# Expert feed-forward rebuilt from dense evaluation of all experts to routed per-expert queues in DRAM with run-time tile selection

A Trainium2 kernel in Tile, reviewed for correctness before it was run.

## The reference

~~~python
import numpy as np
import jax
import jax.numpy as jnp
def _softmax(x, axis=-1):
    return jax.nn.softmax(x, axis=axis)
def _gelu(x):
    return jax.nn.gelu(x, approximate=True)
def _silu(x):
    return jax.nn.silu(x)
def _sigmoid(x):
    return jax.nn.sigmoid(x)
def _layernorm(x, axis=-1, eps=1e-05):
    m = jnp.mean(x, axis=axis, keepdims=True)
    v = jnp.var(x, axis=axis, keepdims=True)
    return (x - m) / jnp.sqrt(v + eps)
def _scatter_add(tgt, idx, src, axis=0):
    return tgt.at[idx].add(src)
def _segment_sum(src, seg, n):
    return jax.ops.segment_sum(src, seg, n)
kernel_name = 'mk_gnn_ffn_d1_gnn_r16_0bcf02'
def setup_inputs(seed: int=0):
    np.random.seed(seed)
    _w = jnp.asarray
    def _rec_inputs():
        import jax
        import jax.numpy as jnp
        _gk = jax.random.key(seed)
        x = -0.0002117 + 1 * jax.random.normal(jax.random.fold_in(_gk, 1), (6250, 256), jnp.float32)
        _s = jax.random.randint(jax.random.fold_in(_gk, 2), (50000,), 0, 6250, jnp.int32)
        _d = jax.random.randint(jax.random.fold_in(_gk, 3), (50000,), 0, 6250, jnp.int32)
        _loop = jnp.arange(6250, dtype=jnp.int32)
        src = jnp.concatenate([_s, _d, _loop])
        dst = jnp.concatenate([_d, _s, _loop])
        _o = jnp.argsort(dst, stable=True)
        src = src[_o]
        dst = dst[_o]
        return (x, src, dst)
    x, src, dst = _rec_inputs()
    def _L0_gnn_setup():
        import jax, jax.numpy as jnp
        import numpy as np
        N_NODES = 6250
        N_EDGES = 100000
        IN_FEATS = 256
        OUT_FEATS = 256
        key = jax.random.key(seed)
        k1, k2, k3, k4, k5, k6 = jax.random.split(key, 6)
        h = jax.random.normal(k1, (N_NODES, IN_FEATS), dtype=jnp.float32)
        norm = jax.random.uniform(k2, (N_NODES, 1), dtype=jnp.float32)
        W = jax.random.normal(k3, (OUT_FEATS, IN_FEATS), dtype=jnp.float32) * (1.0 / np.sqrt(IN_FEATS))
        b = jax.random.normal(k4, (OUT_FEATS,), dtype=jnp.float32) * 0.01
        src = jax.random.randint(k5, (N_EDGES,), 0, N_NODES, dtype=jnp.int32)
        dst = jax.random.randint(k6, (N_EDGES,), 0, N_NODES, dtype=jnp.int32)
        return {'h': h, 'norm': norm, 'W': W, 'b': b, 'src': src, 'dst': dst}
    _L0_gnn_all = _L0_gnn_setup()
    _L0_gnn_in = {k: v for k, v in _L0_gnn_all.items() if k in ('W', 'b')}
    del _L0_gnn_all
    def _L0_ffn_setup():
        import jax, jax.numpy as jnp
        import numpy as np
        B, S, D, H, E, K = (8, 512, 256, 1024, 8, 2)
        key = jax.random.key(seed)
        ks = jax.random.split(key, 7)
        s_in = 1.0 / np.sqrt(D)
        s_hid = 1.0 / np.sqrt(H)
        return {'x': jax.random.normal(ks[0], (B, S, D), dtype=jnp.float32), 'Wg': jax.random.uniform(ks[1], (E, D), jnp.float32, -s_in, s_in), 'bg': jax.random.uniform(ks[2], (E,), jnp.float32, -s_in, s_in), 'W1': jax.random.uniform(ks[3], (E, H, D), jnp.float32, -s_in, s_in), 'b1': jax.random.uniform(ks[4], (E, H), jnp.float32, -s_in, s_in), 'W2': jax.random.uniform(ks[5], (E, D, H), jnp.float32, -s_hid, s_hid), 'b2': jax.random.uniform(ks[6], (E, D), jnp.float32, -s_hid, s_hid)}
    _L0_ffn_all = _L0_ffn_setup()
    _L0_ffn_in = {k: v for k, v in _L0_ffn_all.items() if k in ('Wg', 'bg', 'W1', 'b1', 'W2', 'b2')}
    del _L0_ffn_all
    return {'x': x, 'src': src, 'dst': dst, 'L0_gnn_W': _L0_gnn_in['W'], 'L0_gnn_b': _L0_gnn_in['b'], 'L0_ffn_Wg': _L0_ffn_in['Wg'], 'L0_ffn_bg': _L0_ffn_in['bg'], 'L0_ffn_W1': _L0_ffn_in['W1'], 'L0_ffn_b1': _L0_ffn_in['b1'], 'L0_ffn_W2': _L0_ffn_in['W2'], 'L0_ffn_b2': _L0_ffn_in['b2']}
def reference(x, src, dst, L0_gnn_W, L0_gnn_b, L0_ffn_Wg, L0_ffn_bg, L0_ffn_W1, L0_ffn_b1, L0_ffn_W2, L0_ffn_b2):
    import jax
    import jax.numpy as jnp
    def _L0_gnn_ref(h, norm, W, b, src, dst):
        import jax, jax.numpy as jnp
        import numpy as np
        N_NODES = 6250
        N_EDGES = 100000
        IN_FEATS = 256
        OUT_FEATS = 256
        x = h @ W.T + b
        x = norm * x
        msg = x[src]
        agg = jax.ops.segment_sum(msg, dst, num_segments=h.shape[0])
        return agg * norm
    def _L0_ffn_ref(x, Wg, bg, W1, b1, W2, b2):
        import jax, jax.numpy as jnp
        import numpy as np
        B, S, D, H, E, K = (8, 512, 256, 1024, 8, 2)
        gate_scores = jnp.einsum('bsd,ed->bse', x, Wg) + bg
        topk_scores, topk_idx = jax.lax.top_k(gate_scores, K)
        topk_probs = jax.nn.softmax(topk_scores, axis=-1)
        combine = jnp.sum(topk_probs[..., None] * jax.nn.one_hot(topk_idx, E, dtype=x.dtype), axis=-2)
        out = jnp.zeros_like(x)
        for e in range(E):
            h = jax.nn.relu(jnp.einsum('bsd,hd->bsh', x, W1[e]) + b1[e])
            y = jnp.einsum('bsh,dh->bsd', h, W2[e]) + b2[e]
            out = out + combine[..., e:e + 1] * y
        return out
    deg = jnp.maximum(jax.ops.segment_sum(jnp.ones(dst.shape, jnp.float32), dst, num_segments=6250), 1.0)
    deg_isqrt = deg ** (-0.5)
    x = x + _L0_gnn_ref(_layernorm(x, axis=-1), deg_isqrt[:, None], L0_gnn_W, L0_gnn_b, src, dst)
    x = x + _L0_ffn_ref(_layernorm(x, axis=-1)[None], L0_ffn_Wg, L0_ffn_bg, L0_ffn_W1, L0_ffn_b1, L0_ffn_W2, L0_ffn_b2)[0]
    return x
~~~

## The kernel before

This version passed the check below.

~~~python
from contextlib import ExitStack
import concourse.bass as bass
import concourse.tile as tile
from concourse import mybir
from concourse._compat import with_exitstack
F32 = mybir.dt.float32
BF16 = mybir.dt.bfloat16
I32 = mybir.dt.int32
U32 = mybir.dt.uint32
AF = mybir.ActivationFunctionType
OP = mybir.AluOpType
PSUM = bass.MemoryType.PSUM
DRAM = bass.MemoryType.DRAM
P = 128
N = 6250
NT = 49
NP = NT * P
LAST = N - (NT - 1) * P
D = 256
E = 106250
NC = 831
PADS = NC * P - E
NE = 8
H = 1024
HB = H // P
EPS = 1e-5
COPIES = 3
AHEAD = 12
HC = 16
@with_exitstack
def gnn_ffn(ctx: ExitStack, tc: tile.TileContext, x, srcT, dstT, gW, gb, Wg, bg, W1, b1, W2, b2, out):
    nc = tc.nc
    consts = ctx.enter_context(tc.tile_pool(name="consts", bufs=1))
    dram = ctx.enter_context(tc.tile_pool(name="dram", bufs=1, space=DRAM))
    table = dram.tile([NP, D], F32, name="table")
    sums = [dram.tile([NP + P, D], F32, name=f"sums{k}") for k in range(COPIES)]
    src = consts.tile([P, NC], I32, name="src")
    dst = consts.tile([P, NC], I32, name="dst")
    nc.sync.dma_start(dst, dstT)
    nc.sync.dma_start(src, srcT)
    jp = consts.tile([P, P], I32, name="jp")
    nc.gpsimd.iota(jp, pattern=[[1, P]], base=0, channel_multiplier=-1)
    col_i = consts.tile([P, P], I32, name="col_i")
    nc.gpsimd.iota(col_i, pattern=[[1, P]], base=0, channel_multiplier=0)
    spare_i = consts.tile([P, 1], I32, name="spare_i")
    nc.gpsimd.iota(spare_i, pattern=[[0, 1]], base=NP, channel_multiplier=1)
    ident = consts.tile([P, P], F32, name="ident")
    nc.vector.tensor_scalar(ident, jp, 0.0, None, op0=OP.is_equal)
    before = consts.tile([P, P], F32, name="before")
    nc.vector.tensor_scalar(before, jp, 0.0, None, op0=OP.is_lt)
    col_f = consts.tile([P, P], F32, name="col_f")
    nc.vector.tensor_copy(col_f, col_i)
    col_b = consts.tile([P, P], BF16, name="col_b")
    nc.vector.tensor_copy(col_b, col_i)
    spare = consts.tile([P, 1], F32, name="spare")
    nc.vector.tensor_copy(spare, spare_i)
    ones = consts.tile([1, P], F32, name="ones")
    nc.vector.memset(ones, 1.0)
    xr = consts.tile([P, NT, D], F32, name="xr")
    nc.vector.memset(xr[96:P, NT - 1, :], 0.0)
    for t in range(0, NT, 7):
        full = min(7, NT - 1 - t)
        nc.sync.dma_start(xr[:, t:t + full, :],
                          x[t * P:(t + full) * P, :].rearrange("(t p) d -> p t d", p=P))
    nc.sync.dma_start(xr[:LAST, NT - 1, :], x[(NT - 1) * P:N, :])
    gw = consts.tile([P, 2, D], F32, name="gw")
    nc.scalar.dma_start(gw, gW.rearrange("(k p) o -> p k o", p=P))
    gbs = consts.tile([1, D], F32, name="gbs")
    nc.scalar.dma_start(gbs, gb)
    wg = consts.tile([P, 2, NE], F32, name="wg")
    nc.scalar.dma_start(wg, Wg.rearrange("(k p) e -> p k e", p=P))
    bgs = consts.tile([P, NE], F32, name="bgs")
    nc.scalar.dma_start(bgs, bg.to_broadcast([P, NE]))
    b1s = consts.tile([P, NE * HB], F32, name="b1s")
    nc.scalar.dma_start(b1s, b1)
    b2s = consts.tile([NE, D], F32, name="b2s")
    nc.scalar.dma_start(b2s, b2)
    wts = ctx.enter_context(tc.tile_pool(name="wts", bufs=2))
    w1t, w2t = {}, {}
    def load_expert(e):
        w1t[e] = wts.tile([P, 2, H], F32, name="w1")
        nc.scalar.dma_start(w1t[e], W1[e].rearrange("(k p) h -> p k h", p=P))
        w2t[e] = wts.tile([P, HB, D], F32, name="w2")
        nc.scalar.dma_start(w2t[e], W2[e].rearrange("(k p) d -> p k d", p=P))
    load_expert(0)
    norm = consts.tile([P, NT], F32, name="norm")
    def rsqrt(pool, y, v, shape):
        r = pool.tile(shape, F32, name="rs")
        nc.scalar.activation(r, v, AF.Sqrt)
        nc.vector.reciprocal(y, r)
        s = pool.tile(shape, F32, name="rs2")
        nc.vector.tensor_mul(s, y, y)
        nc.vector.tensor_mul(s, s, v)
        nc.vector.tensor_scalar(s, s, -0.5, 1.5, op0=OP.mult, op1=OP.add)
        nc.vector.tensor_mul(y, y, s)
    def layernorm_stats(pool, tiles, n):
        mv = pool.tile([P, n, 2], F32, name="mv")
        for i, t in enumerate(tiles):
            st = pool.tile([P, 6], F32, name="st")
            nc.vector.bn_stats(st, xr[:, t, :])
            nc.vector.bn_aggr(mv[:, i, :], st)
        v = pool.tile([P, n], F32, name="v")
        nc.vector.tensor_scalar(v, mv[:, :, 1], EPS, None, op0=OP.add)
        rstd = pool.tile([P, n], F32, name="rstd")
        rsqrt(pool, rstd, v, [P, n])
        return mv, rstd
    def normalise(pool, t, i, mv, rstd):
        h = pool.tile([P, D], F32, name="h")
        nc.vector.tensor_scalar(h, xr[:, t, :], mv[:, i, 0:1], rstd[:, i:i + 1],
                                op0=OP.subtract, op1=OP.mult)
        return h
    with (tc.tile_pool(name="deg", bufs=2) as deg, tc.tile_pool(name="lin", bufs=2) as lin,
          tc.tile_pool(name="degp", bufs=1, space=PSUM) as degp,
          tc.tile_pool(name="linp", bufs=2, space=PSUM) as linp):
        zero = deg.tile([P, 10, D], F32, name="zero", bufs=1)
        nc.gpsimd.memset(zero, 0.0)
        for s in sums:
            for t in range(0, NT + 1, 10):
                nc.scalar.dma_start(s[t * P:(t + 10) * P, :].rearrange("(t p) d -> p t d", p=P), zero)
        part = deg.tile([P, NC], I32, name="part", bufs=1)
        hi = deg.tile([P, NC], BF16, name="hi", bufs=1)
        nc.vector.tensor_scalar(part, dst, 7, None, op0=OP.arith_shift_right)
        nc.vector.tensor_copy(hi, part)
        part2 = deg.tile([P, NC], I32, name="part2", bufs=1)
        lo = deg.tile([P, NC], BF16, name="lo", bufs=1)
        nc.vector.tensor_scalar(part2, dst, P - 1, None, op0=OP.bitwise_and)
        nc.vector.tensor_copy(lo, part2)
        count = degp.tile([P, NT], F32, name="count")
        for c0 in range(0, NC, HC):
            n = min(HC, NC - c0)
            ol = deg.tile([P, HC, P], BF16, name="ol")
            nc.vector.tensor_tensor(ol[:, :n, :], col_b[:, None, :].to_broadcast([P, n, P]),
                                    lo[:, c0:c0 + n].unsqueeze(2).to_broadcast([P, n, P]), op=OP.is_equal)
            oh = deg.tile([P, HC, NT], BF16, name="oh")
            nc.vector.tensor_tensor(oh[:, :n, :], col_b[:, None, :NT].to_broadcast([P, n, NT]),
                                    hi[:, c0:c0 + n].unsqueeze(2).to_broadcast([P, n, NT]), op=OP.is_equal)
            for i in range(n):
                nc.tensor.matmul(count, ol[:, i, :], oh[:, i, :], start=(c0 + i == 0), stop=(c0 + i == NC - 1))
        degs = deg.tile([P, NT], F32, name="degs", bufs=1)
        nc.vector.tensor_scalar(degs, count, 1.0, None, op0=OP.max)
        rsqrt(deg, norm, degs, [P, NT])
        for g in range(0, NT, 7):
            mv, rstd = layernorm_stats(lin, range(g, g + 7), 7)
            y = lin.tile([P, 7, D], F32, name="y")
            for i in range(7):
                h = normalise(lin, g + i, i, mv, rstd)
                pt = linp.tile([P, 2, P], F32, name="pt")
                for k in range(2):
                    nc.tensor.transpose(pt[:, k, :], h[:, k * P:(k + 1) * P], ident)
                hT = lin.tile([P, 2, P], F32, name="hT")
                nc.scalar.activation(hT, pt, AF.Copy)
                py = linp.tile([P, D], F32, name="py")
                nc.tensor.matmul(py, ones, gbs, start=True, stop=False)
                for k in range(2):
                    nc.tensor.matmul(py, hT[:, k, :], gw[:, k, :], start=False, stop=(k == 1))
                nc.scalar.activation(y[:, i, :], py, AF.Copy, scale=norm[:, g + i:g + i + 1])
            nc.sync.dma_start(table[g * P:(g + 7) * P, :].rearrange("(t p) d -> p t d", p=P), y)
    with (tc.tile_pool(name="edge", bufs=4) as edge,
          tc.tile_pool(name="edgep", bufs=3, space=PSUM) as edgep):
        dstf = edge.tile([P, NC], F32, name="dstf", bufs=1)
        nc.vector.tensor_copy(dstf, dst)
        rows, same, index = {}, {}, {}
        def gather(c):
            rows[c] = edge.tile([P, D], F32, name="rows", bufs=AHEAD + 4)
            nc.gpsimd.indirect_dma_start(
                out=rows[c], out_offset=None, in_=table[:, :],
                in_offset=bass.IndirectOffsetOnAxis(ap=src[:, c:c + 1], axis=0))
        def compare(c0, n):
            pd = edgep.tile([P, 4, P], F32, name="pd", bufs=2)
            for i in range(n):
                nc.tensor.transpose(pd[:, i, :], dstf[:, c0 + i:c0 + i + 1].to_broadcast([P, P]), ident)
            sm = edge.tile([P, 4, P], F32, name="sm")
            earlier = edge.tile([P, 4], F32, name="earlier")
            scr = edge.tile([P, P], F32, name="scr")
            for i in range(n):
                nc.vector.tensor_scalar(sm[:, i, :], pd[:, i, :], dstf[:, c0 + i:c0 + i + 1], None,
                                        op0=OP.is_equal)
                nc.vector.scalar_tensor_tensor(scr, sm[:, i, :], 1.0, before, op0=OP.mult, op1=OP.mult,
                                               accum_out=earlier[:, i:i + 1])
            first = edge.tile([P, 4], F32, name="first")
            nc.vector.tensor_scalar(first[:, :n], earlier[:, :n], 0.0, None, op0=OP.is_equal)
            away = edge.tile([P, 4], F32, name="away")
            nc.vector.tensor_scalar(away[:, :n], dstf[:, c0:c0 + n], spare, None, op0=OP.subtract)
            nc.vector.tensor_mul(away[:, :n], away[:, :n], first[:, :n])
            ix = edge.tile([P, 4], I32, name="ix")
            nc.vector.tensor_scalar(ix[:, :n], away[:, :n], spare, None, op0=OP.add)
            for i in range(n):
                same[c0 + i] = sm[:, i, :]
                index[c0 + i] = ix[:, i:i + 1]
        def scatter(c):
            ps = edgep.tile([P, D], F32, name="ps")
            nc.tensor.matmul(ps, same.pop(c), rows.pop(c), start=True, stop=True)
            o = edge.tile([P, D], F32, name="o", bufs=8)
            nc.scalar.activation(o, ps, AF.Copy)
            nc.gpsimd.indirect_dma_start(
                out=sums[c % COPIES][:, :],
                out_offset=bass.IndirectOffsetOnAxis(ap=index.pop(c), axis=0),
                in_=o, in_offset=None, compute_op=OP.add)
        for c in range(AHEAD):
            gather(c)
        compare(0, 4)
        for c in range(NC):
            if c % 4 == 0 and c + 4 < NC:
                compare(c + 4, min(4, NC - c - 4))
            if c + AHEAD < NC:
                gather(c + AHEAD)
            scatter(c)
    big = ctx.enter_context(tc.tile_pool(name="big", bufs=1))
    work = ctx.enter_context(tc.tile_pool(name="work", bufs=2))
    ffnp = ctx.enter_context(tc.tile_pool(name="ffnp", bufs=2, space=PSUM))
    xT = big.tile([P, 2, NP], F32, name="xT")
    comb = big.tile([P, NT, NE], F32, name="comb")
    groups = [range(g, min(g + 4, NT)) for g in range(0, NT, 4)]
    def mix(tiles):
        n, t0 = len(tiles), tiles[0]
        for u in range(0, n, 2):
            m = min(2, n - u)
            ag = [work.tile([P, 2, D], F32, name=f"ag{k}") for k in range(COPIES)]
            for k in range(COPIES):
                nc.sync.dma_start(ag[k][:, :m, :], sums[k][(t0 + u) * P:(t0 + u + m) * P, :]
                                  .rearrange("(t p) d -> p t d", p=P))
            for k in range(1, COPIES):
                nc.vector.tensor_add(ag[0][:, :m, :], ag[0][:, :m, :], ag[k][:, :m, :])
            for i in range(m):
                t = t0 + u + i
                nc.vector.scalar_tensor_tensor(xr[:, t, :], ag[0][:, i, :], norm[:, t:t + 1], xr[:, t, :],
                                               op0=OP.mult, op1=OP.add)
        mv, rstd = layernorm_stats(work, tiles, n)
        sc = work.tile([P, n, NE], F32, name="sc")
        for i, t in enumerate(tiles):
            h = normalise(work, t, i, mv, rstd)
            pt = ffnp.tile([P, 2, P], F32, name="pt")
            for k in range(2):
                nc.tensor.transpose(pt[:, k, :], h[:, k * P:(k + 1) * P], ident)
            nc.vector.tensor_copy(xT[:, :, t * P:(t + 1) * P], pt)
            pg = ffnp.tile([P, NE], F32, name="pt")
            for k in range(2):
                nc.tensor.matmul(pg, xT[:, k, t * P:(t + 1) * P], wg[:, k, :], start=(k == 0), stop=(k == 1))
            nc.vector.tensor_add(sc[:, i, :], pg, bgs)
        mx = work.tile([P, n, NE], F32, name="mx")
        ix = work.tile([P, n, NE], U32, name="ix")
        for i in range(n):
            nc.vector.max(mx[:, i, :], sc[:, i, :])
            nc.vector.max_index(ix[:, i, :], mx[:, i, :], sc[:, i, :])
        ixf = work.tile([P, n, 2], F32, name="ixf")
        nc.vector.tensor_copy(ixf, ix[:, :, 0:2])
        ex = work.tile([P, n], F32, name="ex")
        nc.vector.tensor_sub(ex, mx[:, :, 1], mx[:, :, 0])
        nc.scalar.activation(ex, ex, AF.Exp)
        pr = work.tile([P, n, 2], F32, name="pr")
        nc.vector.tensor_scalar(pr[:, :, 1], ex, 1.0, None, op0=OP.add)
        nc.vector.reciprocal(pr[:, :, 0], pr[:, :, 1])
        nc.vector.tensor_mul(pr[:, :, 1], ex, pr[:, :, 0])
        for i, t in enumerate(tiles):
            second = work.tile([P, NE], F32, name="second")
            for j, o in ((0, comb[:, t, :]), (1, second)):
                nc.vector.tensor_scalar(o, col_f[:, :NE], ixf[:, i, j:j + 1], pr[:, i, j:j + 1],
                                        op0=OP.is_equal, op1=OP.mult)
            nc.vector.tensor_add(comb[:, t, :], comb[:, t, :], second)
            pc = ffnp.tile([NE, P], F32, name="pt")
            nc.tensor.transpose(pc, comb[:, t, :], ident)
            cT = work.tile([NE, P], F32, name="cT")
            nc.vector.tensor_copy(cT, pc)
            pb = ffnp.tile([P, D], F32, name="py")
            nc.tensor.matmul(pb, cT, b2s, start=True, stop=True)
            nc.vector.tensor_add(xr[:, t, :], pb, xr[:, t, :])
    def up(e, tiles):
        n = len(tiles) * P
        c0 = tiles[0] * P
        hT = work.tile([P, HB, 512], F32, name="hid")
        for b in range(HB):
            ph = ffnp.tile([P, 512], F32, name="ph", bufs=3)
            for k in range(2):
                nc.tensor.matmul(ph[:, :n], w1t[e][:, k, b * P:(b + 1) * P], xT[:, k, c0:c0 + n],
                                 start=(k == 0), stop=(k == 1))
            nc.scalar.activation(hT[:, b, :n], ph[:, :n], AF.Relu, bias=b1s[:, e * HB + b:e * HB + b + 1])
        return hT
    def down(e, tiles, hT):
        for i, t in enumerate(tiles):
            py = ffnp.tile([P, D], F32, name="py")
            for b in range(HB):
                nc.tensor.matmul(py, hT[:, b, i * P:(i + 1) * P], w2t[e][:, b, :],
                                 start=(b == 0), stop=(b == HB - 1))
            nc.vector.scalar_tensor_tensor(xr[:, t, :], py, comb[:, t, e:e + 1], xr[:, t, :],
                                           op0=OP.mult, op1=OP.add)
        if e == NE - 1:
            t0, t1 = tiles[0], tiles[-1] + 1
            full = min(t1, NT - 1)
            if full > t0:
                nc.sync.dma_start(out[t0 * P:full * P, :].rearrange("(t p) d -> p t d", p=P), xr[:, t0:full, :])
            if t1 == NT:
                nc.sync.dma_start(out[(NT - 1) * P:N, :], xr[:LAST, NT - 1, :])
    mix(groups[0])
    pending = None
    for e in range(NE):
        if e + 1 < NE:
            load_expert(e + 1)
        for g, tiles in enumerate(groups):
            if e == 0 and g + 1 < len(groups):
                mix(groups[g + 1])
            hT = up(e, tiles)
            if pending is not None:
                down(*pending)
            pending = (e, tiles, hT)
    down(*pending)
def kernel(x, src, dst, L0_gnn_W, L0_gnn_b, L0_ffn_Wg, L0_ffn_bg, L0_ffn_W1, L0_ffn_b1, L0_ffn_W2, L0_ffn_b2):
    import numpy as np
    import concourse.bacc as bacc
    from concourse.bass_utils import run_bass_kernel_spmd
    def edges(v, pad):
        return np.ascontiguousarray(np.concatenate([np.asarray(v), pad]).reshape(NC, P).T)
    pad_src = np.zeros(PADS, np.int32)
    pad_dst = np.arange(NP + P - PADS, NP + P, dtype=np.int32)
    arrays = {
        "x": np.ascontiguousarray(x),
        "srcT": edges(src, pad_src),
        "dstT": edges(dst, pad_dst),
        "gW": np.ascontiguousarray(np.asarray(L0_gnn_W).T),
        "gb": np.ascontiguousarray(L0_gnn_b).reshape(1, D),
        "Wg": np.ascontiguousarray(np.asarray(L0_ffn_Wg).T),
        "bg": np.ascontiguousarray(L0_ffn_bg).reshape(1, NE),
        "W1": np.ascontiguousarray(np.asarray(L0_ffn_W1).transpose(0, 2, 1)),
        "b1": np.ascontiguousarray(np.asarray(L0_ffn_b1).reshape(NE * HB, P).T),
        "W2": np.ascontiguousarray(np.asarray(L0_ffn_W2).transpose(0, 2, 1)),
        "b2": np.ascontiguousarray(L0_ffn_b2),
    }
    nc = bacc.Bacc("TRN2", target_bir_lowering=False, num_devices=1)
    args = [nc.dram_tensor(f"in_{n}", a.shape, mybir.dt.from_np(a.dtype), kind="ExternalInput").ap()
            for n, a in arrays.items()]
    args.append(nc.dram_tensor("out", (N, D), F32, kind="ExternalOutput").ap())
    with tile.TileContext(nc) as tc:
        gnn_ffn(tc, *args)
    r = run_bass_kernel_spmd(nc, [{f"in_{n}": a for n, a in arrays.items()}], core_ids=[0])
    return r.results[0]["out"]
~~~

## The change

The feed-forward half stops evaluating all eight experts for every node and computes only the two that the gate selects. Each node's normalised row is scattered into DRAM queue regions, one per expert, at a position given by a prefix count. Tiles of 256 rows are then taken from the fullest queue, with that expert's weights loaded at a run-time offset, and the results are written to a second DRAM buffer. At the end each node gathers its two result rows, scales them by the gate probabilities and adds them, while expert tiles start eight node tiles behind the gating so that the phases overlap.

~~~diff
--- before.py
+++ after.py
@@ -6,8 +6,9 @@
 F32 = mybir.dt.float32
 BF16 = mybir.dt.bfloat16
 I32 = mybir.dt.int32
 U32 = mybir.dt.uint32
+SP = mybir.EngineType.SP
 AF = mybir.ActivationFunctionType
 OP = mybir.AluOpType
 PSUM = bass.MemoryType.PSUM
 DRAM = bass.MemoryType.DRAM
@@ -23,17 +24,25 @@
 NE = 8
 H = 1024
 HB = H // P
 EPS = 1e-5
+FT = 256
+CAP = 27 * FT
+QR = NE * CAP
+LAG = 8
+STEPS = (2 * N + NE * (FT - 1)) // FT
+WB = 2 * H + HB
 COPIES = 3
 AHEAD = 12
 HC = 16
 @with_exitstack
-def gnn_ffn(ctx: ExitStack, tc: tile.TileContext, x, srcT, dstT, gW, gb, Wg, bg, W1, b1, W2, b2, out):
+def gnn_ffn(ctx: ExitStack, tc: tile.TileContext, x, srcT, dstT, gW, gb, Wg, bg, W1, W2, b2, out):
     nc = tc.nc
     consts = ctx.enter_context(tc.tile_pool(name="consts", bufs=1))
     dram = ctx.enter_context(tc.tile_pool(name="dram", bufs=1, space=DRAM))
     table = dram.tile([NP, D], F32, name="table")
+    hq = dram.tile([QR + P, D], F32, name="hq")
+    yq = dram.tile([QR + P, D], F32, name="yq")
     sums = [dram.tile([NP + P, D], F32, name=f"sums{k}") for k in range(COPIES)]
     src = consts.tile([P, NC], I32, name="src")
     dst = consts.tile([P, NC], I32, name="dst")
     nc.sync.dma_start(dst, dstT)
@@ -53,8 +62,12 @@
     col_b = consts.tile([P, P], BF16, name="col_b")
     nc.vector.tensor_copy(col_b, col_i)
     spare = consts.tile([P, 1], F32, name="spare")
     nc.vector.tensor_copy(spare, spare_i)
+    below = consts.tile([P, P], BF16, name="below")
+    nc.vector.tensor_scalar(below, jp, 0.0, None, op0=OP.is_gt)
+    every = consts.tile([P, P], BF16, name="every")
+    nc.vector.memset(every, 1.0)
     ones = consts.tile([1, P], F32, name="ones")
     nc.vector.memset(ones, 1.0)
     xr = consts.tile([P, NT, D], F32, name="xr")
     nc.vector.memset(xr[96:P, NT - 1, :], 0.0)
@@ -70,20 +83,10 @@
     wg = consts.tile([P, 2, NE], F32, name="wg")
     nc.scalar.dma_start(wg, Wg.rearrange("(k p) e -> p k e", p=P))
     bgs = consts.tile([P, NE], F32, name="bgs")
     nc.scalar.dma_start(bgs, bg.to_broadcast([P, NE]))
-    b1s = consts.tile([P, NE * HB], F32, name="b1s")
-    nc.scalar.dma_start(b1s, b1)
     b2s = consts.tile([NE, D], F32, name="b2s")
     nc.scalar.dma_start(b2s, b2)
-    wts = ctx.enter_context(tc.tile_pool(name="wts", bufs=2))
-    w1t, w2t = {}, {}
-    def load_expert(e):
-        w1t[e] = wts.tile([P, 2, H], F32, name="w1")
-        nc.scalar.dma_start(w1t[e], W1[e].rearrange("(k p) h -> p k h", p=P))
-        w2t[e] = wts.tile([P, HB, D], F32, name="w2")
-        nc.scalar.dma_start(w2t[e], W2[e].rearrange("(k p) d -> p k d", p=P))
-    load_expert(0)
     norm = consts.tile([P, NT], F32, name="norm")
     def rsqrt(pool, y, v, shape):
         r = pool.tile(shape, F32, name="rs")
         nc.scalar.activation(r, v, AF.Sqrt)
@@ -204,14 +207,27 @@
                 compare(c + 4, min(4, NC - c - 4))
             if c + AHEAD < NC:
                 gather(c + AHEAD)
             scatter(c)
-    big = ctx.enter_context(tc.tile_pool(name="big", bufs=1))
+    wts = ctx.enter_context(tc.tile_pool(name="wts", bufs=2))
+    keep = ctx.enter_context(tc.tile_pool(name="keep", bufs=1))
     work = ctx.enter_context(tc.tile_pool(name="work", bufs=2))
     ffnp = ctx.enter_context(tc.tile_pool(name="ffnp", bufs=2, space=PSUM))
-    xT = big.tile([P, 2, NP], F32, name="xT")
-    comb = big.tile([P, NT, NE], F32, name="comb")
-    groups = [range(g, min(g + 4, NT)) for g in range(0, NT, 4)]
+    pos = keep.tile([P, NT, 2], I32, name="pos")
+    prob = keep.tile([P, NT, 2], F32, name="prob")
+    first_row = keep.tile([P, NE], F32, name="first_row")
+    nc.vector.tensor_scalar(first_row, col_f[:, :NE], float(CAP), None, op0=OP.mult)
+    filled = keep.tile([P, NE], F32, name="filled")
+    nc.vector.tensor_copy(filled, first_row)
+    taken = keep.tile([P, NE], F32, name="taken")
+    nc.vector.tensor_copy(taken, first_row)
+    valid = keep.tile([P, 1], F32, name="valid")
+    nc.vector.tensor_scalar(valid, spare, float(NP + LAST), None, op0=OP.is_lt)
+    dump = keep.tile([P, 1], F32, name="dump")
+    nc.vector.tensor_scalar(dump, spare, float(QR - NP), None, op0=OP.add)
+    nodump = keep.tile([P, 1], F32, name="nodump")
+    nc.vector.tensor_mul(nodump, dump, valid)
+    nc.vector.tensor_sub(dump, dump, nodump)
     def mix(tiles):
         n, t0 = len(tiles), tiles[0]
         for u in range(0, n, 2):
             m = min(2, n - u)
@@ -226,17 +242,20 @@
                 nc.vector.scalar_tensor_tensor(xr[:, t, :], ag[0][:, i, :], norm[:, t:t + 1], xr[:, t, :],
                                                op0=OP.mult, op1=OP.add)
         mv, rstd = layernorm_stats(work, tiles, n)
         sc = work.tile([P, n, NE], F32, name="sc")
+        h2 = work.tile([P, n, D], F32, name="h2")
         for i, t in enumerate(tiles):
-            h = normalise(work, t, i, mv, rstd)
+            nc.vector.tensor_scalar(h2[:, i, :], xr[:, t, :], mv[:, i, 0:1], rstd[:, i:i + 1],
+                                    op0=OP.subtract, op1=OP.mult)
             pt = ffnp.tile([P, 2, P], F32, name="pt")
             for k in range(2):
-                nc.tensor.transpose(pt[:, k, :], h[:, k * P:(k + 1) * P], ident)
-            nc.vector.tensor_copy(xT[:, :, t * P:(t + 1) * P], pt)
+                nc.tensor.transpose(pt[:, k, :], h2[:, i, k * P:(k + 1) * P], ident)
+            hT = work.tile([P, 2, P], F32, name="hT")
+            nc.vector.tensor_copy(hT, pt)
             pg = ffnp.tile([P, NE], F32, name="pt")
             for k in range(2):
-                nc.tensor.matmul(pg, xT[:, k, t * P:(t + 1) * P], wg[:, k, :], start=(k == 0), stop=(k == 1))
+                nc.tensor.matmul(pg, hT[:, k, :], wg[:, k, :], start=(k == 0), stop=(k == 1))
             nc.vector.tensor_add(sc[:, i, :], pg, bgs)
         mx = work.tile([P, n, NE], F32, name="mx")
         ix = work.tile([P, n, NE], U32, name="ix")
         for i in range(n):
@@ -246,64 +265,146 @@
         nc.vector.tensor_copy(ixf, ix[:, :, 0:2])
         ex = work.tile([P, n], F32, name="ex")
         nc.vector.tensor_sub(ex, mx[:, :, 1], mx[:, :, 0])
         nc.scalar.activation(ex, ex, AF.Exp)
-        pr = work.tile([P, n, 2], F32, name="pr")
+        pr = prob[:, t0:t0 + n, :]
         nc.vector.tensor_scalar(pr[:, :, 1], ex, 1.0, None, op0=OP.add)
         nc.vector.reciprocal(pr[:, :, 0], pr[:, :, 1])
         nc.vector.tensor_mul(pr[:, :, 1], ex, pr[:, :, 0])
+        sel = work.tile([P, 2, n, NE], F32, name="sel")
+        for j in range(2):
+            nc.vector.tensor_tensor(sel[:, j], col_f[:, None, :NE].to_broadcast([P, n, NE]),
+                                    ixf[:, :, j:j + 1].to_broadcast([P, n, NE]), op=OP.is_equal)
+        if tiles[-1] == NT - 1:
+            nc.vector.tensor_scalar(sel[:, :, n - 1, :], sel[:, :, n - 1, :], valid, None, op0=OP.mult)
+        both = work.tile([P, n, NE], BF16, name="both")
+        nc.vector.tensor_add(both, sel[:, 0], sel[:, 1])
+        pp = ffnp.tile([P, 2, n, NE], F32, name="pt")
+        nc.tensor.matmul(pp[:, 0], below, both, start=True, stop=True)
+        nc.tensor.matmul(pp[:, 1], every, both, start=True, stop=True)
+        place = work.tile([P, n, NE], F32, name="place")
+        for i in range(n):
+            nc.vector.tensor_add(place[:, i, :], pp[:, 0, i, :], filled)
+            nc.vector.tensor_add(filled, pp[:, 1, i, :], filled)
+        posf = work.tile([P, n, 2], F32, name="posf")
+        scr = work.tile([P, NE], F32, name="scr")
+        for i in range(n):
+            for j in range(2):
+                nc.vector.scalar_tensor_tensor(scr, sel[:, j, i, :], 1.0, place[:, i, :], op0=OP.mult, op1=OP.mult,
+                                               accum_out=posf[:, i, j:j + 1])
+        if tiles[-1] == NT - 1:
+            nc.vector.tensor_scalar(posf[:, n - 1, :], posf[:, n - 1, :], dump, None, op0=OP.add)
+        nc.vector.tensor_copy(pos[:, t0:t0 + n, :], posf)
         for i, t in enumerate(tiles):
-            second = work.tile([P, NE], F32, name="second")
-            for j, o in ((0, comb[:, t, :]), (1, second)):
-                nc.vector.tensor_scalar(o, col_f[:, :NE], ixf[:, i, j:j + 1], pr[:, i, j:j + 1],
+            for j in range(2):
+                ixs = work.tile([P, 1], I32, name="ixs", bufs=4)
+                nc.vector.tensor_copy(ixs, posf[:, i, j:j + 1])
+                nc.gpsimd.indirect_dma_start(
+                    out=hq[:, :], out_offset=bass.IndirectOffsetOnAxis(ap=ixs, axis=0),
+                    in_=h2[:, i, :], in_offset=None)
+            comb = work.tile([P, 2, NE], F32, name="comb")
+            for j in range(2):
+                nc.vector.tensor_scalar(comb[:, j, :], col_f[:, :NE], ixf[:, i, j:j + 1], pr[:, i, j:j + 1],
                                         op0=OP.is_equal, op1=OP.mult)
-            nc.vector.tensor_add(comb[:, t, :], comb[:, t, :], second)
+            nc.vector.tensor_add(comb[:, 0, :], comb[:, 0, :], comb[:, 1, :])
             pc = ffnp.tile([NE, P], F32, name="pt")
-            nc.tensor.transpose(pc, comb[:, t, :], ident)
+            nc.tensor.transpose(pc, comb[:, 0, :], ident)
             cT = work.tile([NE, P], F32, name="cT")
             nc.vector.tensor_copy(cT, pc)
             pb = ffnp.tile([P, D], F32, name="py")
             nc.tensor.matmul(pb, cT, b2s, start=True, stop=True)
             nc.vector.tensor_add(xr[:, t, :], pb, xr[:, t, :])
-    def up(e, tiles):
-        n = len(tiles) * P
-        c0 = tiles[0] * P
-        hT = work.tile([P, HB, 512], F32, name="hid")
+    def choose():
+        left = work.tile([P, NE], F32, name="left")
+        nc.vector.tensor_sub(left, filled, taken)
+        lm = work.tile([P, NE], F32, name="lm")
+        nc.vector.max(lm, left)
+        li = work.tile([P, NE], U32, name="li")
+        nc.vector.max_index(li, lm, left)
+        lf = work.tile([P, 1], F32, name="lf")
+        nc.vector.tensor_copy(lf, li[:, 0:1])
+        which = work.tile([P, NE], F32, name="which")
+        nc.vector.tensor_scalar(which, col_f[:, :NE], lf, None, op0=OP.is_equal)
+        rowf = work.tile([P, 1], F32, name="rowf")
+        scr = work.tile([P, NE], F32, name="scr")
+        nc.vector.scalar_tensor_tensor(scr, which, 1.0, taken, op0=OP.mult, op1=OP.mult, accum_out=rowf)
+        nc.vector.scalar_tensor_tensor(taken, which, float(FT), taken, op0=OP.mult, op1=OP.add)
+        go = work.tile([P, 2], I32, name="go")
+        nc.vector.tensor_scalar(go[:, 0:1], lf, float(P), None, op0=OP.mult)
+        nc.vector.tensor_copy(go[:, 1:2], rowf)
+        return go
+    def fetch():
+        go = choose()
+        we = nc.values_load(go[0:1, 0:1], engines=(SP,), min_val=0, max_val=(NE - 1) * P)
+        row = nc.values_load(go[0:1, 1:2], engines=(SP,), min_val=0, max_val=QR - FT)
+        xs = work.tile([P, 2, D], F32, name="xs")
+        nc.sync.dma_start(xs, hq[bass.ds(row, FT), :].rearrange("(a p) d -> p a d", p=P))
+        w1 = wts.tile([P, WB], F32, name="w1")
+        nc.sync.dma_start(w1, W1[bass.ds(we, P), :])
+        w2 = wts.tile([P, HB * D], F32, name="w2")
+        nc.sync.dma_start(w2, W2[bass.ds(we, P), :])
+        return row, xs, w1, w2
+    def up(row, xs, w1, w2):
+        px = ffnp.tile([P, 2, FT], F32, name="px", bufs=1)
+        for a in range(2):
+            for k in range(2):
+                nc.tensor.transpose(px[:, k, a * P:(a + 1) * P], xs[:, a, k * P:(k + 1) * P], ident)
+        xT = work.tile([P, 2, FT], F32, name="xT")
+        nc.vector.tensor_copy(xT, px)
+        hid = work.tile([P, HB, FT], F32, name="hid")
         for b in range(HB):
-            ph = ffnp.tile([P, 512], F32, name="ph", bufs=3)
+            ph = ffnp.tile([P, FT], F32, name="ph", bufs=3)
             for k in range(2):
-                nc.tensor.matmul(ph[:, :n], w1t[e][:, k, b * P:(b + 1) * P], xT[:, k, c0:c0 + n],
+                nc.tensor.matmul(ph, w1[:, k * H + b * P:k * H + (b + 1) * P], xT[:, k, :],
                                  start=(k == 0), stop=(k == 1))
-            nc.scalar.activation(hT[:, b, :n], ph[:, :n], AF.Relu, bias=b1s[:, e * HB + b:e * HB + b + 1])
-        return hT
-    def down(e, tiles, hT):
-        for i, t in enumerate(tiles):
+            nc.scalar.activation(hid[:, b, :], ph, AF.Relu, bias=w1[:, 2 * H + b:2 * H + b + 1])
+        return hid
+    def down(row, xs, w1, w2, hid):
+        ys = work.tile([P, 2, D], F32, name="ys")
+        for a in range(2):
             py = ffnp.tile([P, D], F32, name="py")
             for b in range(HB):
-                nc.tensor.matmul(py, hT[:, b, i * P:(i + 1) * P], w2t[e][:, b, :],
+                nc.tensor.matmul(py, hid[:, b, a * P:(a + 1) * P], w2[:, b * D:(b + 1) * D],
                                  start=(b == 0), stop=(b == HB - 1))
-            nc.vector.scalar_tensor_tensor(xr[:, t, :], py, comb[:, t, e:e + 1], xr[:, t, :],
-                                           op0=OP.mult, op1=OP.add)
-        if e == NE - 1:
-            t0, t1 = tiles[0], tiles[-1] + 1
-            full = min(t1, NT - 1)
-            if full > t0:
-                nc.sync.dma_start(out[t0 * P:full * P, :].rearrange("(t p) d -> p t d", p=P), xr[:, t0:full, :])
-            if t1 == NT:
-                nc.sync.dma_start(out[(NT - 1) * P:N, :], xr[:LAST, NT - 1, :])
-    mix(groups[0])
+            nc.vector.tensor_copy(ys[:, a, :], py)
+        nc.sync.dma_start(yq[bass.ds(row, FT), :].rearrange("(a p) d -> p a d", p=P), ys)
+    groups = [range(g, min(g + 4, NT)) for g in range(0, NT, 4)]
+    fetched = []
     pending = None
-    for e in range(NE):
-        if e + 1 < NE:
-            load_expert(e + 1)
-        for g, tiles in enumerate(groups):
-            if e == 0 and g + 1 < len(groups):
-                mix(groups[g + 1])
-            hT = up(e, tiles)
+    done = started = 0
+    def advance(upto):
+        nonlocal pending, done, started
+        while done < upto:
+            while started < min(upto, done + 2):
+                fetched.append(fetch())
+                started += 1
+            f = fetched.pop(0)
+            hid = up(*f)
             if pending is not None:
                 down(*pending)
-            pending = (e, tiles, hT)
+            pending = (*f, hid)
+            done += 1
+    for g, tiles in enumerate(groups):
+        mix(tiles)
+        advance(min(STEPS, max(0, tiles[-1] + 1 - LAG)) if g + 1 < len(groups) else STEPS)
     down(*pending)
+    for g, tiles in enumerate(groups):
+        for t in tiles:
+            for j in range(2):
+                yb = work.tile([P, D], F32, name="yb", bufs=6)
+                ixs = work.tile([P, 1], I32, name="ixs", bufs=4)
+                nc.vector.tensor_copy(ixs, pos[:, t, j:j + 1])
+                nc.gpsimd.indirect_dma_start(
+                    out=yb, out_offset=None, in_=yq[:, :],
+                    in_offset=bass.IndirectOffsetOnAxis(ap=ixs, axis=0))
+                nc.vector.scalar_tensor_tensor(xr[:, t, :], yb, prob[:, t, j:j + 1], xr[:, t, :],
+                                               op0=OP.mult, op1=OP.add)
+        t0, t1 = tiles[0], tiles[-1] + 1
+        full = min(t1, NT - 1)
+        if full > t0:
+            nc.sync.dma_start(out[t0 * P:full * P, :].rearrange("(t p) d -> p t d", p=P), xr[:, t0:full, :])
+        if t1 == NT:
+            nc.sync.dma_start(out[(NT - 1) * P:N, :], xr[:LAST, NT - 1, :])
 def kernel(x, src, dst, L0_gnn_W, L0_gnn_b, L0_ffn_Wg, L0_ffn_bg, L0_ffn_W1, L0_ffn_b1, L0_ffn_W2, L0_ffn_b2):
     import numpy as np
     import concourse.bacc as bacc
     from concourse.bass_utils import run_bass_kernel_spmd
@@ -318,11 +419,13 @@
         "gW": np.ascontiguousarray(np.asarray(L0_gnn_W).T),
         "gb": np.ascontiguousarray(L0_gnn_b).reshape(1, D),
         "Wg": np.ascontiguousarray(np.asarray(L0_ffn_Wg).T),
         "bg": np.ascontiguousarray(L0_ffn_bg).reshape(1, NE),
-        "W1": np.ascontiguousarray(np.asarray(L0_ffn_W1).transpose(0, 2, 1)),
-        "b1": np.ascontiguousarray(np.asarray(L0_ffn_b1).reshape(NE * HB, P).T),
-        "W2": np.ascontiguousarray(np.asarray(L0_ffn_W2).transpose(0, 2, 1)),
+        "W1": np.ascontiguousarray(np.concatenate([
+            np.asarray(L0_ffn_W1).transpose(0, 2, 1).reshape(NE, 2, P, H).transpose(0, 2, 1, 3).reshape(NE * P, 2 * H),
+            np.asarray(L0_ffn_b1).reshape(NE, HB, P).transpose(0, 2, 1).reshape(NE * P, HB)], axis=1)),
+        "W2": np.ascontiguousarray(
+            np.asarray(L0_ffn_W2).transpose(0, 2, 1).reshape(NE, HB, P, D).transpose(0, 2, 1, 3).reshape(NE * P, HB * D)),
         "b2": np.ascontiguousarray(L0_ffn_b2),
     }
     nc = bacc.Bacc("TRN2", target_bir_lowering=False, num_devices=1)
     args = [nc.dram_tensor(f"in_{n}", a.shape, mybir.dt.from_np(a.dtype), kind="ExternalInput").ap()
~~~

## The check

The check is the build for the chip, then a run in the instruction-level simulator with its race detector on. The run must end, and the outputs must be finite and agree with the reference within bounds. The ways it can end:

A. it passes
B. a data race: two accesses to the same memory (SBUF, PSUM or DRAM) that nothing orders, a PSUM bank conflict among them
C. a semaphore race: a wait that different increments can meet, or an increment or clear that is not ordered with a wait and can change what the wait sees
D. deadlock or hang: instructions wait on each other for ever, whether the build finds the cycle, the simulator stops, or the run times out
E. NaN or inf turns up in an output or on the way
F. wrong values: finite, but they differ from the reference by more than the check allows
G. a read of memory that was never written or still holds another tile's data, or an access out of bounds
H. the build refuses the kernel: no space, an operand or instruction that the hardware rules do not allow, or a check of the builder such as low-precision accumulation
I. the chip stops the program with an error

## The review, before the run

**Queue positions.** `below[k,m]` is 1 for k < m, so `pp[:, 0]` is an exclusive prefix count and `pp[:, 1]` the tile total. Both are exact integers in fp32. Queue bases are `e*6912`, and no value exceeds 55,424, which fp32 and int32 hold exactly. The two `start=True` matmuls write disjoint columns of one bank, and each is complete in itself, so the second clears nothing that is needed.

**Scatter indices.** Positions are unique per (node, expert). The 22 padding partitions of tile 48 go to `QR + p`. Within one DMA no row repeats, which the Trainium skill's "DMA: Bandwidth & Descriptors" page requires.

**Step count and capacity.** `STEPS` = 14540 // 256 = 56, the worst case of the sum of ceil(n_e/256). An expert holds at most 6250 rows (25 tiles) against a capacity of 27. At step s ≤ t − 9 the rows left are at least 9·256, so the fullest of eight queues has at least 288. No partial tile is taken before gating ends. The `values_load` limits cover 7·128 and `QR - FT`.

**Weight layouts.** Rows `e*P + p` of W1 hold `[k, h]` and then the bias by block. W2 rows hold `[b, d]`. The slices in `up` and `down` match.

**Ordering.** All traffic on `hq` and `yq` goes through tracked DRAM tiles. Scatter to dynamic read, and dynamic write to gather, are ordered if run-time offsets are treated as covering the whole tensor. `filled` and `taken` live on VectorE only.

**Slots.** `fetch` of step s+1 precedes `down` of s−1, so three `w2` tiles are named with two buffers. The load waits on matmuls that do not depend on it, and the previous version did the same with `load_expert`. `xs` and `hid` need two each.

**Space.** PSUM uses pt 2, py 2, px 1 and ph 3, which is exactly eight banks. SBUF drops because the 50 KB `xT` is gone; the total is roughly 160 KB per partition.

**Build.** `values_load` and `bass.ds` are new here. Many row registers may be live during the last 16 steps. This is a small risk.

**Uninitialised reads.** This is the place that deserves the least trust. `sums` is zeroed, but nothing zeroes `hq` or `yq`. The tiles taken from the queues are disjoint, so `nc.sync.dma_start(xs, hq[bass.ds(row, FT), :]...)` reads 56·256 = 14,336 rows. Only 2·6250 = 12,500 queue rows are ever written. At least 1,836 never-written rows therefore enter `xs` whatever the routing, and in simulation they hold NaN. They are the tails of partial tiles, plus any surplus steps after the queues are empty.

Those rows share a 128-row block with real rows in `nc.tensor.transpose(px[:, k, a * P:(a + 1) * P], xs[:, a, ...], ident)`. The skill's "TensorE: Matmul & The Clock Gate" page describes the transpose as a matmul against the identity. Evaluated as a product, NaN·0 spreads one bad row over the whole block, and real nodes become NaN. If it only moves data, the NaN stays in its own column, then in its own rows of `hid`, `py` and `yq`, which no valid node gathers. Even then NaN passes through the matmuls, Relu and `ys`, where a finite check on the way would stop the run.

A second case is `yq[QR + p]` for p ≥ 106. It is gathered twice in the final loop and never written. `scalar_tensor_tensor` puts NaN into the padding rows of `xr[:, 48, :]`. Only `:LAST` is stored, so this does not reach the output, but it is another NaN on the way.

No line closes this suspicion. It passes only if the transpose is a pure move and nothing but the output is tested. A simulator that reports the first unwritten read by name would make it G.

Chances: A 21%, B 3%, C 1%, D 4%, E 50%, F 2%, G 11%, H 7%, I 1%.

Forecast: E.

## The result

The version produced NaN or inf.

~~~text
NonfiniteError: hq_61 has 1536 nan elements, 2.34375%
~~~

## The repair

A later version passed the same check. Against the failing version:

~~~diff
--- before.py
+++ after.py
@@ -8,6 +8,7 @@
 I32 = mybir.dt.int32
 U32 = mybir.dt.uint32
 SP = mybir.EngineType.SP
+ACT = mybir.EngineType.Activation
 AF = mybir.ActivationFunctionType
 OP = mybir.AluOpType
 PSUM = bass.MemoryType.PSUM
@@ -227,6 +228,15 @@
     nodump = keep.tile([P, 1], F32, name="nodump")
     nc.vector.tensor_mul(nodump, dump, valid)
     nc.vector.tensor_sub(dump, dump, nodump)
+    blank = keep.tile([P, 2 * FT // P, D], F32, name="blank")
+    nc.gpsimd.memset(blank, 0.0)
+    nc.scalar.dma_start(yq[QR:QR + P, :], blank[:, 0, :])
+    def blank_ends():
+        ends = work.tile([1, NE], I32, name="ends", bufs=1)
+        nc.vector.tensor_copy(ends, filled[0:1, :])
+        for e in range(NE):
+            end = nc.values_load(ends[0:1, e:e + 1], engines=(ACT,), min_val=0, max_val=QR - 2 * FT)
+            nc.scalar.dma_start(hq[bass.ds(end, 2 * FT), :].rearrange("(a p) d -> p a d", p=P), blank)
     def mix(tiles):
         n, t0 = len(tiles), tiles[0]
         for u in range(0, n, 2):
@@ -385,6 +395,8 @@
             done += 1
     for g, tiles in enumerate(groups):
         mix(tiles)
+        if g + 1 == len(groups):
+            blank_ends()
         advance(min(STEPS, max(0, tiles[-1] + 1 - LAG)) if g + 1 < len(groups) else STEPS)
     down(*pending)
     for g, tiles in enumerate(groups):
~~~

## Which parts matter

Each of these was run through the same check:

- only the part of the repair at lines 11 to 11 (from `AF = mybir.ActivationFunctionType`) of the failing version: produced NaN or inf, as before
- the repair without its part at lines 388 to 388 (from `advance(min(STEPS, max(0, tiles[-1] + 1 - LAG)) if g + 1 < len(groups)`) of the failing version: produced NaN or inf, as before

## Why

**The fault.** `hq` is allocated with `hq = dram.tile([QR + P, D], F32, name="hq")`, and nothing fills it before use. Its only writer is the scatter in `mix`, which writes one row for each (node, chosen expert) pair, 12,500 queue rows in all, plus the dump rows from `QR` up. The reader is `nc.sync.dma_start(xs, hq[bass.ds(row, FT), :]...)`, which always takes `FT` = 256 rows. The 56 steps advance disjoint tiles, so they read 14,336 rows, and at least 1,836 of those were never written. The simulator holds NaN there.

**The message.** 1536 elements at 2.34375% make a region of 65,536 elements, which is 256 × 256, or `FT` × `D`. The only access to `hq` of that size is the `xs` load, since a scatter moves 128 rows. 1536 is six rows of 256. The reported tile therefore held 250 written rows and six that were not. The check names `hq` itself, so it stopped at the load of that tile, before the tile was transposed.

**When it happens.** While gating runs, the lag keeps at least 9 · 256 rows queued before each pick, so the fullest of eight queues has at least 288. Forty steps are allowed after tile 47. The last 16 run after tile 48, with 12,500 − 10,240 = 2,260 rows left. `choose` takes the largest remainder, so the first short tile appears once every queue has fewer than 256 rows left. A largest remainder of 250 fits the six rows.

**The repair.** The call `blank_ends()`, placed after the last `mix` and before the last `advance`, is decisive. With everything else in the repair present but this call left out, the run gave NaN as before. The function reads the final `filled` values and writes 512 rows of zeros after the end of each queue.

- **Enough rows.** Before a surplus step no queued row is left, so tiles reach at most 55 · 256 − 12,500 = 1,580 rows past the queue ends in total. A surplus step picks the queue with the least overshoot, at most 1,580 / 8, so 197. Its read ends at most 453 rows past the end, and that of a tile that still holds a real row at most 255, both within 512.
- **No real row is overwritten.** 6,250 + 512 = 6,762 is below `CAP` = 6,912, so the zeros never reach the next expert's queue.
- **Placement.** Before the last `mix`, `filled` is not final, and later scatters would move the ends.

This is a cure. The filler rows become defined, and they go to `yq` rows that no valid node gathers.

**Other lines.** `ACT` only supplies the engine name for `values_load`; added alone, it left the NaN. `blank` and its `memset` are the source of the zeros. The write to `yq[QR:QR + P, :]` addresses a second gap: padding partitions 106 to 127 of tile 48 gather `yq[QR + p]`, which `down` never writes. That write is not enough by itself, because it was present in the failing run without the call. Reading the code, the gather would meet NaN without it, but the repair lacking only that line was not run.

**Not settled.** The evidence does not show whether the NaN would have reached the output. The run stopped before the transpose that could spread it to real rows of the same 128-row block.

## On a chip

Nothing shown says what unwritten DRAM holds on a chip. If the stale bits are finite, the code sends the filler results only to rows that no valid node gathers. If they are NaN or inf, the skill's TensorE page describes the transpose as `in.T @ identity`, so as a product they could spoil real nodes in the same 128-row block; no run shows this.

## The review in hindsight

The forecast was right, and so was the place. The deciding step was the row count: "reads 56·256 = 14,336 rows. Only 2·6250 = 12,500 queue rows are ever written", together with the remark that nothing zeroes `hq`. That settles the cause whatever the routing, and the message's six whole rows in a 256-row read agree with it.

One link was weighed later than it mattered. The review asked whether the transpose spreads NaN and placed a possible finite check at "the matmuls, Relu and `ys`". The message names `hq`, so the load itself was enough, and the behaviour of the transpose never came into play.

The second case, `yq[QR + p]` for p ≥ 106, matches a line of the repair, but no run isolates it.

## What to carry to other kernels

When a change packs rows into queues and reads them back in fixed-size tiles, count the distinct rows read over all trips against the rows written; any excess is unwritten memory and needs a defined value. Size the fill for the furthest read, surplus trips included, and, if it starts at the fill pointers, place it after they are final and before the first read that can pass them. Unwritten filler rows whose results nobody uses can still fail a check made at the load.
